# Second-layer-norm scale and bias chain on Pool with its use on ScalarE, plus the placing of pair scores in the TensorE attention loop

A Trainium2 kernel in raw Bass, reviewed for correctness before it was run.

## The reference

~~~python
import numpy as np
import jax
import jax.numpy as jnp
def _softmax(x, axis=-1):
    return jax.nn.softmax(x, axis=axis)
def _gelu(x):
    return jax.nn.gelu(x, approximate=True)
def _silu(x):
    return jax.nn.silu(x)
def _sigmoid(x):
    return jax.nn.sigmoid(x)
def _layernorm(x, axis=-1, eps=1e-05):
    m = jnp.mean(x, axis=axis, keepdims=True)
    v = jnp.var(x, axis=axis, keepdims=True)
    return (x - m) / jnp.sqrt(v + eps)
def _scatter_add(tgt, idx, src, axis=0):
    return tgt.at[idx].add(src)
def _segment_sum(src, seg, n):
    return jax.ops.segment_sum(src, seg, n)
kernel_name = 'mk_lm_tower_d1_tok_ids512_r4_c87c1f'
def setup_inputs(seed: int=0):
    np.random.seed(seed)
    _w = jnp.asarray
    def _rec_inputs():
        import jax
        import jax.numpy as jnp
        _rk = jax.random.key(seed)
        x = jax.random.randint(jax.random.fold_in(_rk, 1), (2, 2048), 0, 50257, jnp.int32)
        return x
    x = _rec_inputs()
    def _L0_tok_setup():
        import jax, jax.numpy as jnp
        import numpy as np
        D_MODEL = 128
        VOCAB = 50257
        BATCH = 8
        SEQ = 512
        def _positional_encoding(seq_len, d_model, dtype):
            pos = jnp.arange(1, seq_len + 1, dtype=jnp.float32)[:, None]
            i = jnp.arange(d_model)
            exponent = jnp.where(i % 2 == 0, i, i + 1).astype(jnp.float32) / d_model
            angle = pos / 10000.0 ** exponent
            pe = jnp.where(i % 2 == 0, jnp.cos(angle), jnp.sin(angle))
            return pe.astype(dtype)
        key = jax.random.key(seed)
        k1, k2, k3 = jax.random.split(key, 3)
        x = jax.random.randint(k1, (BATCH, SEQ), 0, VOCAB)
        W = jax.random.normal(k2, (D_MODEL, VOCAB), dtype=jnp.float32) * 0.02
        b = jax.random.normal(k3, (D_MODEL,), dtype=jnp.float32) * 0.02
        return {'x': x, 'W': W, 'b': b}
    _L0_tok_all = _L0_tok_setup()
    _L0_tok_in = {k: v for k, v in _L0_tok_all.items() if k in ('W', 'b')}
    del _L0_tok_all
    def _L0_attn_setup():
        import jax, jax.numpy as jnp
        import numpy as np
        EPS = 1e-08
        def _cum_mean(t):
            n = t.shape[-1]
            denom = jnp.arange(1, n + 1, dtype=t.dtype)
            return jnp.cumsum(t, axis=-1) / denom
        key = jax.random.key(seed)
        ks = jax.random.split(key, 4)
        b, n, dim, h = (2, 512, 128, 8)
        x = jax.random.normal(ks[0], (b, n, dim), dtype=jnp.float32)
        w_qkv = jax.random.normal(ks[1], (dim, 3 * dim), dtype=jnp.float32) * dim ** (-0.5)
        w_out = jax.random.normal(ks[2], (dim, dim), dtype=jnp.float32) * dim ** (-0.5)
        b_out = jnp.zeros((dim,), dtype=jnp.float32)
        norm_g = jnp.ones((1, h, 1, 1), dtype=jnp.float32)
        norm_b = jnp.zeros((1, h, 1, 1), dtype=jnp.float32)
        return {'x': x, 'w_qkv': w_qkv, 'w_out': w_out, 'b_out': b_out, 'norm_g': norm_g, 'norm_b': norm_b}
    _L0_attn_all = _L0_attn_setup()
    _L0_attn_in = {k: v for k, v in _L0_attn_all.items() if k in ('w_qkv', 'w_out', 'b_out', 'norm_g', 'norm_b')}
    del _L0_attn_all
    def _L0_ffn_setup():
        import jax, jax.numpy as jnp
        import numpy as np
        B, N, DIM = (1, 512, 128)
        DH, H = (64, 8)
        E, FF = (8, 512)
        def _layernorm(x, g, b, eps=1e-05):
            mu = jnp.mean(x, axis=-1, keepdims=True)
            var = jnp.mean(jnp.square(x - mu), axis=-1, keepdims=True)
            return (x - mu) * jax.lax.rsqrt(var + eps) * g + b
        def _l2norm(x, eps=1e-12):
            return x / jnp.sqrt(jnp.sum(jnp.square(x), axis=-1, keepdims=True) + eps)
        key = jax.random.key(seed)
        ks = jax.random.split(key, 12)
        g = lambda k, shape: jax.random.normal(k, shape, jnp.float32) * 0.02
        return {'x': jax.random.normal(ks[0], (B, N, DIM), jnp.float32), 'ln_g': jnp.ones((DIM,), jnp.float32), 'ln_b': jnp.zeros((DIM,), jnp.float32), 'Wq': g(ks[1], (DIM, DIM)), 'Wk': g(ks[2], (DIM, DIM)), 'Wv': g(ks[3], (DIM, DIM)), 'Wo': g(ks[4], (DIM, DIM)), 'qn_g': jnp.ones((DH,), jnp.float32), 'kn_g': jnp.ones((DH,), jnp.float32), 'gate_W': g(ks[5], (DIM, E)), 'gate_b': jnp.zeros((E,), jnp.float32), 'W1': g(ks[6], (E, DIM, FF)), 'b1': jnp.zeros((E, FF), jnp.float32), 'W2': g(ks[7], (E, FF, DIM)), 'b2': jnp.zeros((E, DIM), jnp.float32)}
    _L0_ffn_all = _L0_ffn_setup()
    _L0_ffn_in = {k: v for k, v in _L0_ffn_all.items() if k in ('ln_g', 'ln_b', 'Wq', 'Wk', 'Wv', 'Wo', 'qn_g', 'kn_g', 'gate_W', 'gate_b', 'W1', 'b1', 'W2', 'b2')}
    del _L0_ffn_all
    return {'x': x, 'L0_tok_W': _L0_tok_in['W'], 'L0_tok_b': _L0_tok_in['b'], 'L0_attn_w_qkv': _L0_attn_in['w_qkv'], 'L0_attn_w_out': _L0_attn_in['w_out'], 'L0_attn_b_out': _L0_attn_in['b_out'], 'L0_attn_norm_g': _L0_attn_in['norm_g'], 'L0_attn_norm_b': _L0_attn_in['norm_b'], 'L0_ffn_ln_g': _L0_ffn_in['ln_g'], 'L0_ffn_ln_b': _L0_ffn_in['ln_b'], 'L0_ffn_Wq': _L0_ffn_in['Wq'], 'L0_ffn_Wk': _L0_ffn_in['Wk'], 'L0_ffn_Wv': _L0_ffn_in['Wv'], 'L0_ffn_Wo': _L0_ffn_in['Wo'], 'L0_ffn_qn_g': _L0_ffn_in['qn_g'], 'L0_ffn_kn_g': _L0_ffn_in['kn_g'], 'L0_ffn_gate_W': _L0_ffn_in['gate_W'], 'L0_ffn_gate_b': _L0_ffn_in['gate_b'], 'L0_ffn_W1': _L0_ffn_in['W1'], 'L0_ffn_b1': _L0_ffn_in['b1'], 'L0_ffn_W2': _L0_ffn_in['W2'], 'L0_ffn_b2': _L0_ffn_in['b2']}
def reference(x, L0_tok_W, L0_tok_b, L0_attn_w_qkv, L0_attn_w_out, L0_attn_b_out, L0_attn_norm_g, L0_attn_norm_b, L0_ffn_ln_g, L0_ffn_ln_b, L0_ffn_Wq, L0_ffn_Wk, L0_ffn_Wv, L0_ffn_Wo, L0_ffn_qn_g, L0_ffn_kn_g, L0_ffn_gate_W, L0_ffn_gate_b, L0_ffn_W1, L0_ffn_b1, L0_ffn_W2, L0_ffn_b2):
    import jax
    import jax.numpy as jnp
    def _L0_tok_ref(x, W, b):
        import jax, jax.numpy as jnp
        import numpy as np
        D_MODEL = 128
        VOCAB = 50257
        BATCH = 8
        SEQ = 512
        def _positional_encoding(seq_len, d_model, dtype):
            pos = jnp.arange(1, seq_len + 1, dtype=jnp.float32)[:, None]
            i = jnp.arange(d_model)
            exponent = jnp.where(i % 2 == 0, i, i + 1).astype(jnp.float32) / d_model
            angle = pos / 10000.0 ** exponent
            pe = jnp.where(i % 2 == 0, jnp.cos(angle), jnp.sin(angle))
            return pe.astype(dtype)
        emb = jnp.take(W.T, x, axis=0) + b
        pe = _positional_encoding(x.shape[1], W.shape[0], emb.dtype)
        return emb + pe[None, :, :]
    def _L0_attn_ref(x, w_qkv, w_out, b_out, norm_g, norm_b):
        import jax, jax.numpy as jnp
        import numpy as np
        EPS = 1e-08
        def _cum_mean(t):
            n = t.shape[-1]
            denom = jnp.arange(1, n + 1, dtype=t.dtype)
            return jnp.cumsum(t, axis=-1) / denom
        b, n, dim = x.shape
        h = norm_g.shape[1]
        d = dim // h
        scale = dim ** (-0.5)
        qkv = (x @ w_qkv).reshape(b, n, 3, h, d).transpose(2, 0, 3, 1, 4)
        q, k, v = (qkv[0], qkv[1], qkv[2])
        dots = jnp.einsum('bhid,bhjd->bhij', q, k) * scale
        causal_mask = jnp.triu(jnp.ones((n, n), dtype=bool), k=1)
        dots = jnp.where(causal_mask, 0.0, dots)
        mu = jnp.diagonal(_cum_mean(dots), axis1=-2, axis2=-1)[..., None]
        t = dots - mu
        s = jnp.diagonal(_cum_mean(t * t), axis1=-2, axis2=-1)[..., None]
        normed = t * jax.lax.rsqrt(s + EPS)
        attn = normed * norm_g + norm_b
        attn = jnp.where(causal_mask, 0.0, attn)
        out = jnp.einsum('bhij,bhjd->bhid', attn, v)
        out = out.transpose(0, 2, 1, 3).reshape(b, n, dim)
        return out @ w_out + b_out
    def _L0_ffn_ref(x, ln_g, ln_b, Wq, Wk, Wv, Wo, qn_g, kn_g, gate_W, gate_b, W1, b1, W2, b2):
        import jax, jax.numpy as jnp
        import numpy as np
        B, N, DIM = (1, 512, 128)
        DH, H = (64, 8)
        E, FF = (8, 512)
        def _layernorm(x, g, b, eps=1e-05):
            mu = jnp.mean(x, axis=-1, keepdims=True)
            var = jnp.mean(jnp.square(x - mu), axis=-1, keepdims=True)
            return (x - mu) * jax.lax.rsqrt(var + eps) * g + b
        def _l2norm(x, eps=1e-12):
            return x / jnp.sqrt(jnp.sum(jnp.square(x), axis=-1, keepdims=True) + eps)
        b, n, d = x.shape
        dh = qn_g.shape[0]
        h = d // dh
        hx = _layernorm(x, ln_g, ln_b)
        q = (hx @ Wq).reshape(b, n, h, dh).transpose(0, 2, 1, 3)
        k = (hx @ Wk).reshape(b, n, h, dh).transpose(0, 2, 1, 3)
        v = (hx @ Wv).reshape(b, n, h, dh).transpose(0, 2, 1, 3)
        scale = jnp.sqrt(jnp.float32(dh))
        q = _l2norm(q) * scale * qn_g
        k = _l2norm(k) * scale * kn_g
        scores = jnp.einsum('bhqd,bhkd->bhqk', q, k) * dh ** (-0.5)
        causal = jnp.tril(jnp.ones((n, n), bool))
        scores = jnp.where(causal, scores, jnp.finfo(scores.dtype).min)
        attn = jax.nn.softmax(scores, axis=-1)
        o = jnp.einsum('bhqk,bhkd->bhqd', attn, v)
        y = o.transpose(0, 2, 1, 3).reshape(b, n, d) @ Wo
        gate = jax.nn.softmax(y @ gate_W + gate_b, axis=-1)
        hid = jax.nn.gelu(jnp.einsum('bnd,edf->bnef', y, W1) + b1)
        eo = jnp.einsum('bnef,efd->bned', hid, W2) + b2
        out = jnp.einsum('bned,bne->bnd', eo, gate)
        return out
    h = _L0_tok_ref(x, L0_tok_W, L0_tok_b)
    h = h + _L0_attn_ref(_layernorm(h, axis=-1), L0_attn_w_qkv, L0_attn_w_out, L0_attn_b_out, L0_attn_norm_g, L0_attn_norm_b)
    h = h + _L0_ffn_ref(_layernorm(h, axis=-1), L0_ffn_ln_g, L0_ffn_ln_b, L0_ffn_Wq, L0_ffn_Wk, L0_ffn_Wv, L0_ffn_Wo, L0_ffn_qn_g, L0_ffn_kn_g, L0_ffn_gate_W, L0_ffn_gate_b, L0_ffn_W1, L0_ffn_b1, L0_ffn_W2, L0_ffn_b2)
    return h
_drawn_inputs = setup_inputs
def setup_inputs(seed=0):
    import zlib
    import numpy as np
    out = dict(_drawn_inputs(seed))
    spreads = {'L0_attn_b_out': (0.0, 2.0),
     'L0_attn_norm_g': (1.0, 0.2),
     'L0_attn_norm_b': (0.0, 0.1),
     'L0_ffn_ln_g': (1.0, 0.6),
     'L0_ffn_ln_b': (0.0, 0.8),
     'L0_ffn_qn_g': (1.0, 0.6),
     'L0_ffn_kn_g': (1.0, 0.6),
     'L0_ffn_gate_b': (0.0, 2.0),
     'L0_ffn_b1': (0.0, 2.0),
     'L0_ffn_b2': (0.0, 2.0)}
    factors = {'L0_ffn_Wq': 8.0,
     'L0_ffn_Wk': 8.0,
     'L0_ffn_Wv': 8.0,
     'L0_ffn_Wo': 8.0,
     'L0_ffn_gate_W': 8.0,
     'L0_ffn_W1': 8.0,
     'L0_ffn_W2': 8.0}
    for name, (base, spread) in spreads.items():
        noise = np.random.default_rng([zlib.crc32(name.encode()), seed]).standard_normal(out[name].shape)
        drawn = base * np.exp(spread * noise) if base else spread * noise
        out[name] = jnp.asarray(drawn.astype(out[name].dtype))
    for name, factor in factors.items():
        out[name] = (out[name] * factor).astype(out[name].dtype)
    return out
~~~

## The kernel before

This version passed the check below.

Parts that the change does not touch are left out, as marked.

~~~python
from contextlib import ExitStack
import numpy as np
import concourse.bass as bass
from concourse import mybir
F32 = mybir.dt.float32
F16 = mybir.dt.float16
I32 = mybir.dt.int32
ALU = mybir.AluOpType
ACT = mybir.ActivationFunctionType
AX = mybir.AxisListType.X
P = 128
B, N, D = 2, 2048, 128
NT = N // P
T = B * NT
HA, DA = 8, 16
HS, DS = 2, 64
E, FF = 8, 512
FT = FF // P
NQ = N // 512
CH = 512
LN_EPS = 1e-5
DOT_EPS = 1e-8 * D
L2_EPS = 1e-12
NEG = -60000.0
WS = 64.0
VW = 2 * DS + 1
XW = 2 * DA + 2
C_ID, C_U, C_L, C_LAST, C_ROW, C_HEAD, C_INV, C_POS = 0, 128, 256, 384, 512, 516, 524, 540
C_END = C_POS + NT * D
R_TB, R_BO, R_GB, R_NG, R_NB = 0, 128, 256, 264, 272
R_END = 280
K_LG, K_LB, K_QG, K_KG, K_B1 = 0, 1, 2, 3, 4
K_END = K_B1 + E * FT
def tower(nc, ids, emb_rows, consts, consts16, rows, cols, w_qkv, w_out, w_sm, w_o, w_gate, w12_rows, b2, out):
    with ExitStack() as ctx:
        def sb(name, shape, dt=F32):
            return ctx.enter_context(nc.sbuf_tensor(name, shape, dt))
        def sem(name):
            return ctx.enter_context(nc.semaphore(name))
# ... lines 40 to 109 left out
        mv2 = sb("mv2", [P, NT, B, 2])
        rr = sb("rr", [P, NT, 4, B])
        x2_all = sb("x2", [P, 2, B, D])
        hxT_all = sb("hxT", [P, 2, B, P])
# ... lines 114 to 121 left out
        def late(n, dt=F32):
            piece = room[:, later[0]:later[0] + n]
            later[0] += n
            assert later[0] <= 8448
            return piece.bitcast(F16) if dt == F16 else piece
        p32 = late(QR * CH).rearrange("p (i t) -> p i t", t=CH)
        phi = late(PR * CH // 2, F16).rearrange("p (i t) -> p i t", t=CH)
# ... lines 129 to 144 left out
        ps = ctx.enter_context(nc.psum_tensor("ps", [P, 8, 512], F32))
        names = """load_c load_a load_w load_s load_stage load_stage1 whigh_ready wlow_ready setup stats veps
            rstd hb_ready xn_ready xnT_ps xn0_sb xsT_sb x0_link qkT_ps qkT_sb qkv_ps qkv_sb dt_ps
            dt_sb sq_act sq_dve state_ps sgc_ready sg_ready x_ps var_ready r_ready gr_ready grmu_ready coef ao_ready aoT_ps
            aoT_sb pr_ps h1_ready attn0 attnT0_ps attnT0_sb front_link core_link direct_link pos_ready stats2
            st2_link agg2 rr_ready x2_ready x2T_ps hxT_sb qkv2_ps sqqk ss_ready rn_ready qkn_ready
            vhi_ready vlo_ready qkd_ps hi_ready lo_ready sm_ps sm_used max_link mneg mrow_ps mrow_sb s_ps
            s_used p_ready phi_dve plo_pool plo_dve pv_done o_link o_used oT_ps oT_sb y_ps yhi_ready ylo_ready
            lg_ps lg_link lg_ready eg_ready gate_ready gT_ps gT_sb b2_ps h2_ready hid_ps hid_ready hhi_ready
            hlo_even hlo_odd neg2 eps_set x_sb v_link ao_link w2_done eo_used stored"""
        S = {name: sem(name) for name in names.split()}
        GATHERED = [sem(f"gathered{c}") for c in range(NT)]
        NPIECE = 2 * E * FF // 512
        NEARLY = 13
        SUMS = [xall[i][:, :, D:].rearrange("p b (h w) -> p b h w", w=XW) for i in range(2)]
        V1 = [xall[i][:, :, 0:D] for i in range(2)]
        STAGED = ["load_stage", "load_stage1"]
        QB = [1, 6]
        RING = 4
        HBANK = [0, 1, 2, 3]
        EBANK = [4, 6]
        LAST = B * NQ - 1
        NEXP = B * NQ * E
        ds = bass.ds
        WAT = {c: [n for n in range(NEARLY) if n + 1 == c] for c in range(NT)}
# ... lines 170 to 203 left out
        def _(pool):
            g = nc.gpsimd
            pool.wait_ge(S["load_c"], 16)
            def gather(t0, t1):
                for t in range(t0, t1):
# ... lines 209 to 211 left out
            gather(0, B)
            g.memset(mhalf[:], -0.5).then_inc(S["setup"], 1)
            g.memset(ln_eps, LN_EPS).then_inc(S["setup"], 1)
            gather(B, 2 * B)
            pool.wait_ge(S["setup"], 2)
            def front(c, par):
                pool.wait_ge(S["stats"], c + 1)
                g.tensor_tensor(rs[par][:], mv[par][:, :, 1], ln_eps, ALU.add).then_inc(S["veps"], 1)
                pool.wait_ge(S["veps"], c + 1)
                g.tensor_tensor(rs[par][:], rs[par][:], mhalf[:, 0:B], ALU.pow).then_inc(S["rstd"], 1)
            def out_bias(c):
                pool.wait_ge(S["xn_ready"], c + 1)
                g.tensor_tensor(h_all[:, ds(2 * c, 2), :], h_all[:, ds(2 * c, 2), :],
                                row[:, R_BO:R_BO + D].unsqueeze(1).to_broadcast([P, B, D]),
                                ALU.add).then_inc(S["hb_ready"], 1)
            def state_add(c):
                for b in range(B):
                    pool.wait_ge(S["sgc_ready"], 2 * c + b + 1)
                    g.tensor_tensor(sg[:, b], sg[:, b], sgc[:, b], ALU.add).then_inc(S["sg_ready"], 1)
            def coefs(c):
                pool.wait_ge(S["var_ready"], c + 1)
                g.tensor_tensor(sm[:, 4], sm[:, 3], mhalf[:].rearrange("p (b h) -> p b h", b=B),
                                ALU.pow).then_inc(S["r_ready"], 1)
                pool.wait_ge(S["r_ready"], c + 1)
                g.tensor_tensor(sm[:, 5], sm[:, 4], row[:, R_NG:R_NG + HA].unsqueeze(1).to_broadcast([P, B, HA]),
                                ALU.mult).then_inc(S["gr_ready"], 1)
                pool.wait_ge(S["gr_ready"], c + 1)
                g.tensor_tensor(sm[:, 6], sm[:, 5], sm[:, 0], ALU.mult).then_inc(S["grmu_ready"], 1)
                pool.wait_ge(S["grmu_ready"], c + 1)
                g.tensor_tensor(sm[:, 7], row[:, R_NB:R_NB + HA].unsqueeze(1).to_broadcast([P, B, HA]), sm[:, 6],
                                ALU.subtract).then_inc(S["coef"], 1)
            def last_coefs(b):
                n = NT + b
                pool.wait_ge(S["var_ready"], NT)
                g.tensor_tensor(sm[:, 4, b], sm[:, 3, b], mhalf[:, 0:HA], ALU.pow).then_inc(S["r_ready"], 1)
                pool.wait_ge(S["r_ready"], n)
                g.tensor_tensor(sm[:, 5, b], sm[:, 4, b], row[:, R_NG:R_NG + HA], ALU.mult).then_inc(S["gr_ready"], 1)
                pool.wait_ge(S["gr_ready"], n)
                g.tensor_tensor(sm[:, 6, b], sm[:, 5, b], sm[:, 0, b], ALU.mult).then_inc(S["grmu_ready"], 1)
                pool.wait_ge(S["grmu_ready"], n)
                g.tensor_tensor(sm[:, 7, b], row[:, R_NB:R_NB + HA], sm[:, 6, b], ALU.subtract).then_inc(S["coef"], 1)
            def weights_low(n):
                piece = w12[:, 4 * n:4 * n + 4]
                pool.wait_ge(S["whigh_ready"], n + 1)
                g.tensor_tensor(piece[:, :, 1, :], scaled[n % 2].rearrange("p (w d) -> p w d", d=D),
                                piece[:, :, 0, :], ALU.subtract).then_inc(S["wlow_ready"], 1)
            def both_norms(c):
                pool.wait_ge(S["stats2"], c + 1)
                g.tensor_tensor(rr[:, c, 1], rr[:, c, 0], mhalf[:, 0:B], ALU.pow).then_inc(S["neg2"], 1)
                pool.wait_ge(S["neg2"], c + 1)
                g.tensor_tensor(rr[:, c, 3], rr[:, c, 1], rr[:, c, 2], ALU.mult).then_inc(S["rr_ready"], 1)
            front(0, 0)
            gather(4, 6)
            for i in range(2):
                g.memset(kv[i][:, :, :, 2 * DA:2 * DA + 1], 1.0).then_inc(S["setup"], 1)
                g.memset(kv[i][:, :, :, 2 * DA + 1:], 0.0).then_inc(S["setup"], 1)
            g.memset(sg[:], 0.0).then_inc(S["setup"], 1)
            front(1, 1)
            g.memset(v16[:, :, :, DS:DS + 1], 1.0).then_inc(S["setup"], 1)
            g.memset(mpad[:], 0.0).then_inc(S["setup"], 1)
            pool.wait_ge(S["setup"], 9)
            pool.wait_ge(S["load_a"], 32)
            out_bias(0)
            out_bias(1)
            gather(6, 16)
            coefs(0)
            state_add(0)
            front(2, 0)
            def step_a(c, nxt, more=2, tail=True):
                if c >= 3:
                    both_norms(c - 3)
                if tail:
                    coefs(c - 1)
                state_add(c)
                if more >= 2:
                    front(c + 2, 1 - nxt)
                if more:
                    out_bias(c + 1)
                for n in WAT[c - 1]:
                    weights_low(n)
                if 16 + 2 * c <= T:
                    gather(14 + 2 * c, 16 + 2 * c)
            step_a(1, 0, tail=False)
            for c in range(2, NT - 2, 2):
                for u in range(2):
                    step_a(c + u, 1 - u)
            def l2_factors(c):
                par = c % 2
                pool.wait_ge(S["ss_ready"], c + 1)
                g.tensor_tensor(ss[:, par, 1], ss[:, par, 0], mhalf[:, 0:8], ALU.pow).then_inc(S["rn_ready"], 1)
            both_norms(NT - 5)
            coefs(NT - 3)
            state_add(NT - 2)
            for n in WAT[NT - 3]:
                weights_low(n)
            g.memset(qk2[:, :, DS:], L2_EPS).then_inc(S["eps_set"], 1)
            out_bias(NT - 1)
            both_norms(NT - 4)
            coefs(NT - 2)
            l2_factors(0)
            both_norms(NT - 3)
            for c in range(NT):
                if c + 1 < NT:
                    l2_factors(c + 1)
                if c in (1, 2):
                    last_coefs(c - 1)
                if c == 3:
                    both_norms(NT - 2)
                if c == 8:
                    both_norms(NT - 1)
            def low_y(m):
                pool.wait_ge(S["yhi_ready"], m + 1)
                g.tensor_tensor(ylo[:, m * CH:(m + 1) * CH], y32, yhi[:, m * CH:(m + 1) * CH],
                                ALU.subtract).then_inc(S["ylo_ready"], 1)
            for s in range(NSTEP + LAG):
                for i in (2 * s, 2 * s + 1):
                    if s < NSTEP and on_pool(i):
                        lo = STEPS[s][2] * P
                        pool.wait_ge(S["p_ready"], copies(i))
                        if i >= PR:
                            pool.wait_ge(S["pv_done"], i - PR + 1)
                        g.tensor_tensor(plo[:, i % PR, lo:], p32[:, i % QR, lo:], phi[:, i % PR, lo:], ALU.subtract
                                        ).then_inc(S["plo_pool"], 1)
                for m in range(LAST):
                    if s == YAT[m] + 3:
                        low_y(m)
            weights_low(NEARLY)
            weights_low(NEARLY + 1)
            low_y(LAST)
            weights_low(NEARLY + 2)
        @block.scalar
        def _(act):
# ... lines 344 to 352 left out
            def queries_keys(c, par, first=False):
                act.wait_ge(S["qkT_ps"], c + 1)
                if not first:
                    a.copy(kT[par].rearrange("p b t -> p (b t)"), ps[:, 1, B * P:])
                spread = ps[:, 1, B * P:] if first else ps[:, 1, 0:B * P]
                for z in range(4):
                    a.activation(qv[par][:, z].rearrange("p b t -> p (b t)"), spread,
                                 ACT.Copy, scale=cst[:, C_ROW + z:C_ROW + z + 1])
                a.copy(qT[par].rearrange("p b t -> p (b t)"), ps[:, 1, 0:B * P]).then_inc(S["qkT_sb"], 1)
            def rows_out(c, par, b, read=True):
                act.wait_ge(S["qkv_ps"], 2 * c + b + 1)
                if read and b == 0:
                    act.wait_ge(S["var_ready"], c - 1)
                a.copy(qk[par][:, b], ps[:, 2, 0:2 * D])
                a.copy(kv[par][:, b, :, 0:2 * DA].rearrange("p h (a e) -> p a h e", e=DA),
                       ps[:, 2, D:3 * D].rearrange("p (a h e) -> p a h e", a=2, e=DA)).then_inc(S["qkv_sb"], 1)
            def sums_out(c, cur, b, first=False, read=True):
                act.wait_ge(S["x_ps"], 2 * c + b + 1)
                if first:
                    a.copy(V1[cur][:, b], ps[:, 5 + b, 0:D])
                    a.copy(SUMS[cur][:, b, :, DA:2 * DA],
                           ps[:, 5 + b, D:D + HA * XW].rearrange("p (h w) -> p h w", w=XW)[:, :, DA:2 * DA]
                           ).then_inc(S["x_sb"], 1)
                else:
                    if read and b == 0:
                        act.wait_ge(S["ao_ready"], c - 1)
                    a.copy(xall[cur][:, b], ps[:, 5 + b, 0:D + HA * XW]).then_inc(S["x_sb"], 1)
# ... lines 380 to 382 left out
            def weights_high(n):
                act.wait_ge(S[STAGED[n % 2]], 16 * (n // 2 + 1))
                raw = stage[n % 2] if n < NEARLY else late_stage[n % 2]
                a.activation(w12[:, 4 * n:4 * n + 4, 0, :], raw.rearrange("p (w d) -> p w d", d=D),
                             ACT.Copy, scale=WS)
# ... lines 388 to 397 left out
            for b in range(B):
                if b == 0:
# ... lines 400 to 403 left out
                    act.wait_ge(S["sq_act"], 1)
                else:
                    act.wait_ge(S["sq_dve"], 1)
                act.wait_ge(S["attnT0_ps"], b + 1)
# ... lines 408 to 433 left out
            def squares(c):
                q = QB[c % 2]
                act.wait_ge(S["qkv2_ps"], c + 1)
                if c:
                    act.wait_ge(S["ss_ready"], c)
                else:
                    act.wait_ge(S["wlow_ready"], NEARLY - 1)
                a.activation(qk2[:, :, 0:DS].rearrange("p (b g) e -> p b g e", b=B),
                             ps[:, q:q + B, 0:2 * D].rearrange("p b (g e) -> p b g e", e=DS), ACT.Square
                             ).then_inc(S["sqqk"], 1)
                a.copy(v16[:, 2 * c:2 * c + B, :, 0:DS],
                       ps[:, q:q + B, 2 * D:3 * D].rearrange("p b (h d) -> p b h d", h=HS)).then_inc(S["vhi_ready"], 1)
            def high_qk(c):
                act.wait_ge(S["qkd_ps"], c + 1)
                bank = t_bank(c)
                a.activation(chunk(qh, c), ps[:, bank, 0:2 * P].rearrange("p (b t) -> p b t", b=B),
                             ACT.Copy, scale=qkg8[:])
                a.activation(chunk(kh, c), ps[:, bank, 2 * P:].rearrange("p (b t) -> p b t", b=B),
                             ACT.Copy, scale=col[:, K_KG:K_KG + 1]).then_inc(S["hi_ready"], 1)
            normed_T(0)
            squares(0)
            normed_T(1)
            for b in range(B):
                sums_out(NT - 1, 1, b)
            ao_out(NT - 2)
            squares(1)
            normed_T(2)
            def normed2(c):
                act.wait_ge(S["rr_ready"], c + 1)
                act.wait_ge(S["x2T_ps"], c - 1)
                for b in range(B):
                    last = a.activation(x2[c % 2][:, b], h_all[:, 2 * c + b, :], ACT.Identity,
                                        bias=rr[:, c, 3, b:b + 1], scale=rr[:, c, 1, b:b + 1])
                last.then_inc(S["x2_ready"], 1)
            def step_b(c):
                if c and c + 3 < NT:
                    normed_T(c + 3)
                if c + 2 < NT:
                    squares(c + 2)
                high_qk(c)
                if c == 4:
                    ao_out(NT - 1)
                if c == 0:
                    normed_T(3)
                if c + 4 < NT:
                    normed2(c + 4)
            normed2(3)
            for c in range(BTAIL):
                step_b(c)
            def max_row(it):
                act.wait_ge(S["mrow_ps"], it + 1)
                a.copy(qm[:, it % 2], ps[:, 5, :]).then_inc(S["mrow_sb"], 1)
            def out_part(m, j):
                if j == 1:
                    act.wait_ge(S["oT_ps"], m + 1)
                    a.copy(oT, ps[:, 5, :]).then_inc(S["oT_sb"], 1)
                if j == 2:
                    act.wait_ge(S["y_ps"], m + 1)
                    if m:
                        act.wait_ge(S["ylo_ready"], m)
                    a.copy(y32, ps[:, 5, :])
                    a.copy(yhi[:, m * CH:(m + 1) * CH], ps[:, 5, :]).then_inc(S["yhi_ready"], 1)
                if j == 3:
                    act.wait_ge(S["lg_ready"], m + 1)
                    a.activation(gt[:, 1], gt[:, 0], ACT.Exp).then_inc(S["eg_ready"], 1)
                if j == 4:
                    act.wait_ge(S["gT_ps"], m + 1)
                    a.activation(gT[:], ps[0:4 * E, 5, 0:P], ACT.Copy, scale=WS).then_inc(S["gT_sb"], 1)
            max_row(0)
            for s in range(NSTEP + LAG + 6):
                if s < NSTEP:
                    lo = STEPS[s][2] * P
                    for i in (2 * s, 2 * s + 1):
# ... lines 507 to 525 left out
            for n in range(NEXP):
                for f in range(FT):
                    k = n % E * FT + f
                    act.wait_ge(S["hid_ps"], n * FT + f + 1)
                    act.wait_ge(S["hlo_even" if f % 2 == 0 else "hlo_odd"], 2 * n + f // 2 + 1)
                    a.activation(hid[:, f], ps[:, HBANK[f], :], ACT.Gelu_apprx_tanh,
                                 bias=col[:, K_B1 + k:K_B1 + k + 1], scale=1.0 / WS).then_inc(S["hid_ready"], 1)
# ... lines 533 to 537 left out
        def _(dve):
            v = nc.vector
            for i, (name, size) in enumerate([("hid_ready", RING), ("w2_done", RING), ("hlo_even", 2), ("hlo_odd", 2),
                                              ("eo_used", 8)]):
                v.memset(credit[:, i:i + 1], 0.0).then_inc(S[name], size)
            def token_bias(c0, c1):
                v.tensor_tensor(pos[:, c0:c1], pos[:, c0:c1], row[:, R_TB:R_TB + D].unsqueeze(1).to_broadcast([P, c1 - c0, D]),
                                ALU.add).then_inc(S["pos_ready"], 1)
            dve.wait_ge(S["load_a"], 32)
# ... lines 547 to 563 left out
            def normed(c, par):
                dve.wait_ge(S["rstd"], c + 1)
                dve.wait_ge(S["stats"], c + 1)
                for b in range(B):
                    last = v.tensor_scalar(xn[par][:, b], h_all[:, ds(2 * c + b, 1), :].rearrange("p a d -> p (a d)"),
                                           mv[par][:, b, 0:1], rs[par][:, b:b + 1], ALU.subtract, ALU.mult)
                last.then_inc(S["xn_ready"], 1)
            def state_out(c, b, first=False):
# ... lines 572 to 574 left out
                v.tensor_tensor(sgc[:, b].rearrange("p (h w) -> p h w", w=XW),
                                ps[:, 7, 0:HA * XW].rearrange("p (h w) -> p h w", w=XW),
                                head.unsqueeze(2).to_broadcast([P, HA, XW]), ALU.mult).then_inc(S["sgc_ready"], 1)
            def h1_out(c):
                dve.wait_ge(S["pr_ps"], c + 1)
# ... lines 580 to 589 left out
            dve.wait_ge(S["x0_link"], 1)
            v.tensor_scalar(x0[:], x0[:], -1.0 / P, None, ALU.mult).then_inc(S["x0_link"], 1)
            normed(1, 1)
            dve.wait_ge(S["load_w"], 64)
            v.tensor_scalar(qkg8[:], col[:, K_QG:K_QG + 1], float(DS) ** 0.5, None, ALU.mult).then_inc(S["pos_ready"], 1)
            token_bias(2, NT)
            dve.wait_ge(S["pos_ready"], 3)
# ... lines 597 to 604 left out
            for b in range(B):
                bank = (3, 6)[b]
                dve.wait_ge(S["dt_ps"], b + 1)
                v.tensor_tensor(dtm[:, b], ps[:, bank:bank + 2, :].rearrange("p z (h j) -> p (z h) j", j=P), low_h,
                                ALU.mult).then_inc(S["dt_sb"], 1)
            for b in range(B):
                dve.wait_ge(S["dt_sb"], b + 1)
                link(v.tensor_reduce(sm[:, 1, b], dtm[:, b], AX, ALU.add))
                link(v.tensor_scalar(sm[:, 0, b], sm[:, 1, b], inv0, None, ALU.mult))
                for h in range(HA):
                    last = v.scalar_tensor_tensor(dtm[:, b, h], dtm[:, b, h], sm[:, 0, b, h:h + 1], lower,
                                                  ALU.subtract, ALU.mult)
                last.then_inc(S["attn0"], 1)
            dve.wait_ge(S["attn0"], 2)
            v.tensor_tensor(sq[:, 1], dtm[:, 1], dtm[:, 1], ALU.mult).then_inc(S["sq_dve"], 1)
            dve.wait_ge(S["sq_dve"], 1)
            link(v.tensor_reduce(sm[:, 1, 1], sq[:, 1], AX, ALU.add))
            dve.wait_ge(S["sq_act"], 1)
            v.tensor_scalar(sm[:, 3], sm[:, 1], inv0, DOT_EPS, ALU.mult, ALU.add).then_inc(S["var_ready"], 1)
            for b in range(B):
                state_out(0, b, first=True)
            def outputs(c, cur, first=False):
                dve.wait_ge(S["coef"], c + 1 if c < NT - 1 else NT + 1)
                dve.wait_ge(S["x_sb"], 2 * c + 2)
                if not first:
                    dve.wait_ge(S["aoT_ps"], c)
                shift = row[:, R_NB:R_NB + HA].unsqueeze(1).to_broadcast([P, B, HA]) if first else sm[:, 7]
                v.tensor_tensor(ao.rearrange("p b (h e) -> p b h e", e=DA), SUMS[cur][:, :, :, DA:2 * DA],
                                sm[:, 5].unsqueeze(3).to_broadcast([P, B, HA, DA]), ALU.mult)
# ... lines 634 to 639 left out
            def variances(c, cur):
                k = 4 * (c - 1)
                dve.wait_ge(S["x_sb"], 2 * c + 2)
                v.tensor_tensor(prod.rearrange("p b (h e) -> p b h e", e=DA), SUMS[cur][:, :, :, 0:DA],
                                qk[cur][:, :, 0:D].rearrange("p b (h e) -> p b h e", e=DA), ALU.mult).then_inc(S["core_link"], 1)
                inv = cst[:, ds(C_INV + c, 1)]
                v.tensor_scalar(sm[:, 0].unsqueeze(3), SUMS[cur][:, :, :, 2 * DA:2 * DA + 1], inv, None, ALU.mult
# ... lines 647 to 650 left out
                dve.wait_ge(S["core_link"], k + 2)
                v.tensor_tensor(sm[:, 2], sm[:, 0], sm[:, 0], ALU.mult).then_inc(S["core_link"], 1)
                dve.wait_ge(S["core_link"], k + 4)
                v.scalar_tensor_tensor(sm[:, 1], ab[:], inv, sm[:, 2], ALU.mult, ALU.subtract
# ... lines 655 to 657 left out
            def masked(c, b):
                dve.wait_ge(S["dt_ps"], 2 * c + b + 1)
                dve.wait_ge(S["x_ps"], 2 * c + b - 1)
                v.tensor_tensor(dtm[:, b], ps[:, 3:5, :].rearrange("p z (h j) -> p (z h) j", j=P),
                                upper.unsqueeze(1).to_broadcast([P, HA, P]), ALU.mult).then_inc(S["dt_sb"], 1)
            def stats2(c):
                par = c % 2
# ... lines 665 to 673 left out
                v.tensor_scalar(rr[:, c, 0], mv2[:, c, :, 1], 1.0 + LN_EPS, LN_EPS * LN_EPS, ALU.mult, ALU.add)
                v.tensor_scalar(rr[:, c, 2], mv2[:, c, :, 0], -1.0, None, ALU.mult).then_inc(S["stats2"], 1)
            def step_a(c, nxt, more=2, first=False):
                cur = 1 - nxt
# ... lines 678 to 694 left out
            for c in range(2, NT - 2, 2):
                for u in range(2):
                    step_a(c + u, 1 - u)
            def normed2(c):
                par = c % 2
                dve.wait_ge(S["rr_ready"], c + 1)
                for b in range(B):
                    last = v.tensor_scalar(x2[par][:, b], h_all[:, 2 * c + b, :],
# ... lines 703 to 716 left out
            def unit_qk(c):
# ... lines 718 to 721 left out
                v.tensor_tensor(qkn[:].rearrange("p b (g e) -> p b g e", e=DS),
                                ps[:, q:q + B, 0:4 * DS].rearrange("p b (g e) -> p b g e", e=DS),
                                ss[:, c % 2, 1].rearrange("p (b g) -> p b g", b=B).unsqueeze(3)
                                .to_broadcast([P, B, 4, DS]), ALU.mult).then_inc(S["qkn_ready"], 1)
            def low_qk(c):
                bank = t_bank(c)
# ... lines 728 to 803 left out
            def out_part(m, j):
# ... lines 805 to 814 left out
                if j == 4:
# ... lines 816 to 820 left out
                    v.scalar_tensor_tensor(gs[:, m], gt[:, 1], 1.0 / WS, gl[:, 2].unsqueeze(2).to_broadcast([P, 4, E]),
                                           ALU.mult, ALU.mult).then_inc(S["gate_ready"], 1)
                if j == 5:
                    dve.wait_ge(S["b2_ps"], m + 1)
# ... lines 825 to 827 left out
            def head_out(it):
# ... lines 829 to 834 left out
                v.tensor_tensor(och[:].rearrange("p r (h d) -> p h r d", h=HS), o[:, :, :, 0:DS],
                                rl[:].unsqueeze(3).to_broadcast([P, HS, 4, DS]), ALU.mult).then_inc(S["o_used"], 1)
            for s in range(NSTEP + LAG + 8):
                if s == 0:
# ... lines 839 to 871 left out
            def add_rows(n, r):
# ... lines 873 to 880 left out
                v.scalar_tensor_tensor(hr, ps[:, EBANK[n % 2], r * D:(r + 1) * D], gs[:, m, r, n % E:n % E + 1], hr,
                                       ALU.mult, ALU.add).then_inc(S["eo_used"], 1)
            def halves(n, f):
                s = n * FT + f
# ... lines 885 to 891 left out
                v.tensor_tensor(hlo[:, f], hid[:, f], hhi[:, f], ALU.subtract
                                ).then_inc(S["hlo_even" if f % 2 == 0 else "hlo_odd"], 1)
            for n in range(NEXP):
                for f in range(FT):
# ... lines 896 to 901 left out
        def _(pe):
# ... lines 903 to 1104 left out
            def row_scores(r, h):
                if (r, h) == (0, 0):
                    pe.wait_ge(S["hi_ready"], 4)
                else:
                    pe.wait_ge(S["sm_used"], 2 * r + h)
                half, w = slice(h * DS, (h + 1) * DS), (r + 1) * P
# ... lines 1111 to 1115 left out
            def lone_scores(it, r, kb, w, k, h):
# ... lines 1117 to 1120 left out
                if g < 10:
                    pe.wait_ge(S["lo_ready"], NT - 1)
                else:
                    pe.wait_ge(S["sm_used"], g - 1)
                if it == 2 and (r, kb) == (0, 0):
                    pe.wait_ge(S["hi_ready"], NT)
                last = mm(ps[:, 3 + g % 2, 0:w], qh[half, q:q + P], kh[half, at:at + w], stop=kb < c)
# ... lines 1128 to 1131 left out
                guard = S["sm_used"], g + 1
            def pair_scores(it, r, kb, w, k):
                nonlocal guard
                c, b = ITEMS[it]
# ... lines 1136 to 1160 left out
            def scores(s):
# ... lines 1162 to 1175 left out
                for still, moving in ((kh, qh), (kl, qh), (kh, ql)):
                    for h in range(HS):
                        half = slice(h * DS, (h + 1) * DS)
                        mm(ps[:, (2 * s + h) % 3, lo:], still[half, at:at + P], moving[half, q0 + lo:q0 + CH],
                           start=still is kh and moving is qh, stop=False)
                if diag:
                    for z in range(2):
# ... lines 1183 to 1222 left out
                    bank5 = S["h2_ready"], m + 1
            def values(s, h):
                it, kt, r0, diag = STEPS[s]
                b = ITEMS[it][1]
                first = s in FIRST
                if s == 0 and h == 0:
                    pe.wait_ge(S["lo_ready"], NT)
                if first and it and h == 0:
                    pe.wait_ge(S["o_used"], it)
                i = 2 * s + h
                pe.wait_ge(S[low_sem(i)], low_count(i))
                vt = v16[:, 2 * kt + b, h, :]
                for r in range(r0, 4):
                    o = ps[:, 6 + h, r * (DS + 1):(r + 1) * (DS + 1)]
                    mm(o, phi[:, i % PR, r * P:(r + 1) * P], vt[:, 0:DS + 1], start=first and r == 0)
                    mm(o[:, 0:DS], phi[:, i % PR, r * P:(r + 1) * P], vt[:, DS + 1:], start=False)
                    last = mm(o, plo[:, i % PR, r * P:(r + 1) * P], vt[:, 0:DS + 1], start=False)
                last.then_inc(S["pv_done"], 1)
            max_row(0)
            for s in range(NSTEP + LAG + 6):
                if s < NSTEP:
                    scores(s)
                if s < 2:
                    unit_T(NT - 2 + s)
                lone = [(*part, h) for part in MSLOT.get(s, ()) if part[0] in ALONE for h in range(HS)]
                pairs = [part for part in MSLOT.get(s, ()) if part[0] not in ALONE]
                assert not (lone and pairs)
                for part in lone[:1]:
                    lone_scores(*part)
                for part in pairs[:-1]:
                    pair_scores(*part)
                if s in RAT:
                    max_row(RAT[s])
                if LAG <= s < NSTEP + LAG:
                    values(s - LAG, 0)
                for part in lone[1:2]:
                    lone_scores(*part)
                if LAG <= s < NSTEP + LAG:
                    values(s - LAG, 1)
                for part in lone[2:]:
                    lone_scores(*part)
                for m in range(LAST):
                    if s - YAT[m] in PE_Y:
                        out_part(m, PE_Y.index(s - YAT[m]) + 1)
                for part in pairs[-1:]:
                    pair_scores(*part)
            pe.wait_ge(S["wlow_ready"], NEARLY)
            pe.wait_ge(S["s_used"], 2 * NSTEP)
            pe.wait_ge(S["sm_used"], NMAX)
            pe.wait_ge(S["o_used"], len(ITEMS))
            def up(n, f):
                pe.wait_ge(S["hid_ready"], n * FT + f + 1)
                if n % E == 0 and f == 0:
                    pe.wait_ge(S["ylo_ready"], n // E + 1)
                w = n % E * FT + f
                y = slice(n // E * CH, (n // E + 1) * CH)
                o = ps[:, HBANK[f], :]
                mm(o, w12[:, w, 0, :], yhi[:, y], stop=False)
                mm(o, w12[:, w, 0, :], ylo[:, y], start=False, stop=False)
                mm(o, w12[:, w, 1, :], yhi[:, y], start=False).then_inc(S["hid_ps"], 1)
            def down(n, f):
                pe.wait_ge(S["hlo_even" if f % 2 == 0 else "hlo_odd"], 2 * n + f // 2 + 1 + 2)
                if f == 0:
                    pe.wait_ge(S["eo_used"], 4 * n + 4)
                    if NEARLY - E <= n < E:
                        pe.wait_ge(S["wlow_ready"], E + n + 1)
                w = E * FT + n % E * FT + f
                for r in range(4):
                    o = ps[:, EBANK[n % 2], r * D:(r + 1) * D]
                    hi, lo = hhi[:, f, r * P:(r + 1) * P], hlo[:, f, r * P:(r + 1) * P]
                    mm(o, hi, w12[:, w, 0, :], start=(f == 0 and r == 0), stop=False)
                    mm(o, hi, w12[:, w, 1, :], start=False, stop=False)
                    last = mm(o, lo, w12[:, w, 0, :], start=False, stop=f == FT - 1)
# ... lines 1296 to 1307 left out
ALONE = (1, 2)
def plan():
# ... lines 1310 to 1312 left out
    for it, (c, b) in enumerate(items):
        first.append(len(steps))
        steps += [(it, 4 * c + d, d, True) for d in range(4)] + [(it, kt, 0, False) for kt in range(4 * c)]
        if it:
            for kb in range(c + 1):
                for r in range(4):
                    parts.append((it, r, kb, CH if kb < c else (r + 1) * P, k))
                    k += HS if it in ALONE else 1
    due = [None, 2, 6] + [f - 3 for f in first[3:]]
    mslot, done, credit = {}, 0, 0.0
    for s in range(1, len(steps)):
        left = [(sum(p[0] <= it for p in parts) - done, due[it] - s) for it in range(1, len(items)) if due[it] >= s]
        credit += max((n / (d + 1) for n, d in left), default=0)
        count = max([int(credit + 1e-6)] + [n - 2 * d for n, d in left])
        for part in parts[done:done + count]:
            mslot.setdefault(s, []).append(part)
        done, credit = done + count, max(credit - count, 0)
    assert done == len(parts)
    for it in range(1, len(items)):
        assert max(s for s, ps in mslot.items() for p in ps if p[0] == it) <= due[it]
    rat = {first[it] - 1: it for it in range(1, len(items))}
    o_at = [e - 1 + LAG for e in first[1:] + [len(steps)]]
    y_at = []
    for m in range(len(items)):
        y_at.append(max(o_at[m], y_at[-1] + 9) if m else o_at[0])
    return items, steps, first, mslot, rat, o_at, y_at
BTAIL = NT - 2
NWARM = 4
PR, QR = 6, 6
WLATE = [2, 7, 13]
LAG = 2
K16 = 8
PE_Y, ACT_Y, DVE_Y = [1, 2, 3, 7, 8], [1, 2, 4, 7], [3, 5, 9]
ITEMS, STEPS, FIRST, MSLOT, RAT, OAT, YAT = plan()
NSTEP = len(STEPS)
NMAX = 8 + sum(HS if part[0] in ALONE else 1 for parts in MSLOT.values() for part in parts)
PE_AT, ACT_AT, DVE_AT = [1, 6, 11, 18, 23], [5, 10, 16, 22], [12, 16, 24]
def chunk(x, c):
    return x[:].rearrange("p (b t) -> p b t", b=B)[:, :, c * P:(c + 1) * P]
def t_bank(c):
    return 6 if c == NT - 1 else 3 + c % 2
def x2_bank(c):
    return {0: 1, 1: 7, 2: 5}.get(c, 0)
def on_pool(i):
    s = i // 2
    if s >= NSTEP - 18:
        return i % 2 == 0
    return i % 2 == 0 or len(MSLOT.get(s, ())) != 1 or s < 16 or s % 2 == 0
def rounded(i):
    return i >= 2 * (NSTEP - 18) and i % 2 == 1
def copies(i):
    return sum(not rounded(j) for j in range(i + 1))
def low_sem(i):
    return "plo_pool" if on_pool(i) else "plo_dve"
def low_count(i):
    return sum(on_pool(j) == on_pool(i) for j in range(i + 1))
def constants():
    c = np.zeros((P, C_END), np.float32)
    i = np.arange(P)
# ... lines 1372 to 1395 left out
def kernel(**inputs):
# ... lines 1397 to 1403 left out
    cols = np.concatenate([a["L0_ffn_ln_g"][:, None], a["L0_ffn_ln_b"][:, None],
                           np.tile(a["L0_ffn_qn_g"], 2)[:, None], np.tile(a["L0_ffn_kn_g"], 2)[:, None],
# ... lines 1406 to 1426 left out
    args = [nc.dram_tensor(k, v.shape, _mybir.dt.from_np(v.dtype), kind="ExternalInput").ap()
            for k, v in arrays.items()]
    args.append(nc.dram_tensor("out", (B * N, D), F32, kind="ExternalOutput").ap())
# ... lines 1430 to 1433 left out
~~~

## The change

The change shortens the Pool work that sits between `stats2` and the normalised rows. `both_norms` now only raises the variance to -1/2 and signals `rr_ready`. The product with the negated mean, which only the ScalarE form of `normed2` needs, is done for several chunks at once in `mean_parts` and signalled on `neg2`. ScalarE issues `normed2(c + 4)` at the head of each step after step 0 so that TensorE gets its rows sooner, and TensorE splits the pair scores of a step around the value products, with a different split from step `CLOSE` on.

~~~diff
--- before.py
+++ after.py
@@ -256,11 +256,12 @@
                 g.tensor_tensor(piece[:, :, 1, :], scaled[n % 2].rearrange("p (w d) -> p w d", d=D),
                                 piece[:, :, 0, :], ALU.subtract).then_inc(S["wlow_ready"], 1)
             def both_norms(c):
                 pool.wait_ge(S["stats2"], c + 1)
-                g.tensor_tensor(rr[:, c, 1], rr[:, c, 0], mhalf[:, 0:B], ALU.pow).then_inc(S["neg2"], 1)
-                pool.wait_ge(S["neg2"], c + 1)
-                g.tensor_tensor(rr[:, c, 3], rr[:, c, 1], rr[:, c, 2], ALU.mult).then_inc(S["rr_ready"], 1)
+                g.tensor_tensor(rr[:, c, 1], rr[:, c, 0], mhalf[:, 0:B], ALU.pow).then_inc(S["rr_ready"], 1)
+            def mean_parts(c0, c1):
+                pool.wait_ge(S["rr_ready"], c1)
+                g.tensor_tensor(rr[:, c0:c1, 3], rr[:, c0:c1, 1], rr[:, c0:c1, 2], ALU.mult).then_inc(S["neg2"], c1 - c0)
             front(0, 0)
             gather(4, 6)
             for i in range(2):
                 g.memset(kv[i][:, :, :, 2 * DA:2 * DA + 1], 1.0).then_inc(S["setup"], 1)
@@ -308,12 +309,15 @@
             out_bias(NT - 1)
             both_norms(NT - 4)
             coefs(NT - 2)
             l2_factors(0)
+            mean_parts(3, 7)
             both_norms(NT - 3)
             for c in range(NT):
                 if c + 1 < NT:
                     l2_factors(c + 1)
+                if c in (0, 4, 8):
+                    mean_parts(7 + c, min(11 + c, NT))
                 if c in (1, 2):
                     last_coefs(c - 1)
                 if c == 3:
                     both_norms(NT - 2)
@@ -458,15 +462,17 @@
             ao_out(NT - 2)
             squares(1)
             normed_T(2)
             def normed2(c):
-                act.wait_ge(S["rr_ready"], c + 1)
+                act.wait_ge(S["neg2"], c - 2)
                 act.wait_ge(S["x2T_ps"], c - 1)
                 for b in range(B):
                     last = a.activation(x2[c % 2][:, b], h_all[:, 2 * c + b, :], ACT.Identity,
                                         bias=rr[:, c, 3, b:b + 1], scale=rr[:, c, 1, b:b + 1])
                 last.then_inc(S["x2_ready"], 1)
             def step_b(c):
+                if c and c + 4 < NT:
+                    normed2(c + 4)
                 if c and c + 3 < NT:
                     normed_T(c + 3)
                 if c + 2 < NT:
                     squares(c + 2)
@@ -474,10 +480,9 @@
                 if c == 4:
                     ao_out(NT - 1)
                 if c == 0:
                     normed_T(3)
-                if c + 4 < NT:
-                    normed2(c + 4)
+                    normed2(4)
             normed2(3)
             for c in range(BTAIL):
                 step_b(c)
             def max_row(it):
@@ -1246,11 +1251,12 @@
                     unit_T(NT - 2 + s)
                 lone = [(*part, h) for part in MSLOT.get(s, ()) if part[0] in ALONE for h in range(HS)]
                 pairs = [part for part in MSLOT.get(s, ()) if part[0] not in ALONE]
                 assert not (lone and pairs)
+                closing = min(len(pairs), 1) if s >= CLOSE else len(pairs) // 2
                 for part in lone[:1]:
                     lone_scores(*part)
-                for part in pairs[:-1]:
+                for part in pairs[:len(pairs) - closing]:
                     pair_scores(*part)
                 if s in RAT:
                     max_row(RAT[s])
                 if LAG <= s < NSTEP + LAG:
@@ -1260,13 +1266,17 @@
                 if LAG <= s < NSTEP + LAG:
                     values(s - LAG, 1)
                 for part in lone[2:]:
                     lone_scores(*part)
+                if s < CLOSE:
+                    for part in pairs[len(pairs) - closing:]:
+                        pair_scores(*part)
                 for m in range(LAST):
                     if s - YAT[m] in PE_Y:
                         out_part(m, PE_Y.index(s - YAT[m]) + 1)
-                for part in pairs[-1:]:
-                    pair_scores(*part)
+                if s >= CLOSE:
+                    for part in pairs[len(pairs) - closing:]:
+                        pair_scores(*part)
             pe.wait_ge(S["wlow_ready"], NEARLY)
             pe.wait_ge(S["s_used"], 2 * NSTEP)
             pe.wait_ge(S["sm_used"], NMAX)
             pe.wait_ge(S["o_used"], len(ITEMS))
@@ -1340,8 +1350,9 @@
 NWARM = 4
 PR, QR = 6, 6
 WLATE = [2, 7, 13]
 LAG = 2
+CLOSE = 36
 K16 = 8
 PE_Y, ACT_Y, DVE_Y = [1, 2, 3, 7, 8], [1, 2, 4, 7], [3, 5, 9]
 ITEMS, STEPS, FIRST, MSLOT, RAT, OAT, YAT = plan()
 NSTEP = len(STEPS)
~~~

## The check

The check is the build for the chip, then a run in the instruction-level simulator with its race detector on. The run must end, and the outputs must be finite and agree with the reference within bounds. The ways it can end:

A. it passes
B. a data race: two accesses to the same memory (SBUF, PSUM or DRAM) that nothing orders, a PSUM bank conflict among them
C. a semaphore race: a wait that different increments can meet, or an increment or clear that is not ordered with a wait and can change what the wait sees
D. deadlock or hang: instructions wait on each other for ever, whether the build finds the cycle, the simulator stops, or the run times out
E. NaN or inf turns up in an output or on the way
F. wrong values: finite, but they differ from the reference by more than the check allows
G. a read of memory that was never written or still holds another tile's data, or an access out of bounds
H. the build refuses the kernel: no space, an operand or instruction that the hardware rules do not allow, or a check of the builder such as low-precision accumulation
I. the chip stops the program with an error

## The review, before the run

**Pool: `rr_ready` and `neg2`, the riskiest part.** NT is 2048 // 128 = 16. `rr_ready` now rises by one for each `both_norms(c)`, at the pow. `mean_parts(c0, c1)` begins with `pool.wait_ge(S["rr_ready"], c1)`, so the pows for chunks 0 to c1-1 must already stand earlier in Pool's own stream.

Pool's calls in program order:
- `step_a` runs for c = 1 to 13 and calls `both_norms(c - 3)` from c = 3, so chunks 0 to 10 are done and `rr_ready` is 11.
- `both_norms(NT - 5)` and `both_norms(NT - 4)` bring it to 13.
- `mean_parts(3, 7)` needs 7, which is met, and `neg2` becomes 4.
- `both_norms(NT - 3)` brings it to 14.
- Loop c = 0: `mean_parts(7, 11)` needs 11, which is met, and `neg2` becomes 8.
- Loop c = 3: `both_norms(NT - 2)` brings it to 15.
- Loop c = 4: `mean_parts(11, 15)` needs 15, which is met, and `neg2` becomes 12.
- Loop c = 8: `mean_parts(7 + c, min(11 + c, NT))` is `mean_parts(15, 16)` and needs 16. `rr_ready` is 15.

The sixteenth increment comes from `both_norms(NT - 1)` under `if c == 8:`. That statement stands below the new `if c in (0, 4, 8):` in the same loop body. Pool therefore waits for an increment that its own later instruction must make. In the visible code only `both_norms` raises `rr_ready`, and the earlier version's wait of c + 1 fits exactly one increment per chunk. No other engine can release the wait.

**What follows from it.** Pool never reaches `l2_factors(10)`, so `rn_ready` stops at 10 and the q/k normalisation of chunk 10 has no factors. ScalarE's `normed2(15)` waits for `neg2` of 13 and it stays at 12. TensorE cannot finish the chunks, and the run cannot end.

**ScalarE `normed2`.** Its wait `neg2 >= c - 2` matches an origin at chunk 3: chunk 3 needs 1, chunk 7 needs 5, chunk 11 needs 9, and chunk 15 needs 13. The total of 4 + 4 + 4 + 1 is 13, so the counts are right; only the placing of the last batch is wrong. Chunks 0 to 2 are never given slot 3, and ScalarE starts at `normed2(3)`.

**Earlier cross-engine waits.** `normed2(3)` now waits behind `l2_factors(0)`. That needs `squares(0)`, which ScalarE issued before. `mean_parts(7, 11)` stands behind `l2_factors(1)`, which needs `squares(1)`, also issued before `normed2(3)`. `mean_parts(11, 15)` stands behind `l2_factors(5)`, which needs `squares(5)` in `step_b(3)`; the `normed2(7)` ahead of it needs only `neg2` of 5. No cycle is found before loop c = 8.

**Memory order.** `mean_parts` reads `rr[:, c, 1]` behind the wait on `rr_ready`. It reads `rr[:, c, 2]` behind Pool's earlier wait on `stats2`. ScalarE reads slots 1 and 3 behind `neg2`. `x2[c % 2]` is still guarded by `x2T_ps >= c - 1`. DVE's `normed2` waits on `rr_ready` for slot 1. These are safe.

**Shapes and increments.** `rr[:, c0:c1, 3]` is [P, 4, 2] or [P, 1, 2] on all three operands. Increments above one by a compute instruction already occur in the `credit` memsets. The pow and multiply compute the same values as before.

**TensorE split.** `pairs[:len(pairs) - closing]` and `pairs[len(pairs) - closing:]` cover every pair once and in order, for zero pairs too, and only one closing branch runs per step. From step 36 the old order is kept. Bank use in `pair_scores` is not fully visible, so the moved half carries some risk, but the loop over score steps comes after the point where Pool stops.

The place that deserves the least trust is `mean_parts(7 + c, min(11 + c, NT))` at c = 8, ahead of `both_norms(NT - 1)`.

A 1%, B 1%, C 1%, D 95%, E 0.3%, F 0.7%, G 0.3%, H 0.5%, I 0.2%

Forecast: D

## The result

The version deadlocked.

~~~text
DeadlockException: Deadlock detected!
simulate(): machine quiescent with 17 timeline(s) still parked — deadlock:
  core 0 I-1632: parked on SemWait { wait: SyncWait { sync_type: semaphore, id: 154, ant_name: Some("qkv2_ps"), wait_mode: sem_ge_imm, wait_value: Some(13), wait_reg: None }, receive_overhead_ns: 4 }
  core 0 I-4485: parked on SemWait { wait: SyncWait { sync_type: semaphore, id: 157, ant_name: Some("rn_ready"), wait_mode: sem_ge_imm, wait_value: Some(11), wait_reg: None }, receive_overhead_ns: 11 }
  core 0 I-625: parked on SemWait { wait: SyncWait { sync_type: semaphore, id: 150, ant_name: Some("rr_ready"), wait_mode: sem_ge_imm, wait_value: Some(16), wait_reg: None }, receive_overhead_ns: 35 }
  core 0 I-627: parked on DeviceAcquire { device: Engine { engine: Pool, component: WAIT_STAGE }, role: OTHER, parts: DeviceParts { mask: 65535, mode: 0 } }
  core 0 I-629: parked on DeviceAcquire { device: Engine { engine: Pool, component: WAIT_STAGE }, role: OTHER, parts: DeviceParts { mask: 65535, mode: 0 } }
  core 0 I-631: parked on DeviceAcquire { device: Engine { engine: Pool, component: WAIT_STAGE }, role: OTHER, parts: DeviceParts { mask: 65535, mode: 0 } }
  core 0 I-633: parked on DeviceAcquire { device: Engine { engine: Pool, component: WAIT_STAGE }, role: OTHER, parts: DeviceParts { mask: 65535, mode: 0 } }
  core 0 I-635: parked on DeviceAcquire { device: Engine { engine: Pool, component: WAIT_STAGE }, role: OTHER, parts: DeviceParts { mask: 65535, mode: 0 } }
  core 0 I-637: parked on DeviceAcquire { device: Engine { engine: Pool, component: WAIT_STAGE }, role: OTHER, parts: DeviceParts { mask: 65535, mode: 0 } }
  core 0 I-639: parked on DeviceAcquire { device: Engine { engine: Pool, component: WAIT_STAGE }, role: OTHER, parts: DeviceParts { mask: 65535, mode: 0 } }
  core 0 I-641: parked on DeviceAcquire { device: Engine { engine: Pool, component: WAIT_STAGE }, role: OTHER, parts: DeviceParts { mask: 65535, mode: 0 } }
  core 0 I-649: parked on DeviceAcquire { device: Engine { engine: Pool, component: ISSUE_QUEUE }, role: OTHER, parts: DeviceParts { mask: 65535, mode: 0 } }
  core 0 I-8024: parked on SemWait { wait: SyncWait { sync_type: semaphore, id: 158, ant_name: Some("qkn_ready"), wait_mode: sem_ge_imm, wait_value: Some(11), wait_reg: None }, receive_overhead_ns: 12 }
  core 0 I-91: parked on SemWait { wait: SyncWait { sync_type: semaphore, id: 154, ant_name: Some("qkv2_ps"), wait_mode: sem_ge_imm, wait_value: Some(16), wait_reg: None }, receive_overhead_ns: 0 
~~~

## The repair

A later version passed the same check. Against the failing version:

~~~diff
--- before.py
+++ after.py
@@ -309,20 +309,20 @@
             out_bias(NT - 1)
             both_norms(NT - 4)
             coefs(NT - 2)
             l2_factors(0)
             mean_parts(3, 7)
             both_norms(NT - 3)
             for c in range(NT):
                 if c + 1 < NT:
                     l2_factors(c + 1)
-                if c in (0, 4, 8):
-                    mean_parts(7 + c, min(11 + c, NT))
+                if c in (0, 4, 9):
+                    mean_parts(*{0: (7, 11), 4: (11, 15), 9: (15, 16)}[c])
                 if c in (1, 2):
                     last_coefs(c - 1)
                 if c == 3:
                     both_norms(NT - 2)
                 if c == 8:
                     both_norms(NT - 1)
             def low_y(m):
                 pool.wait_ge(S["yhi_ready"], m + 1)
                 g.tensor_tensor(ylo[:, m * CH:(m + 1) * CH], y32, yhi[:, m * CH:(m + 1) * CH],
~~~

## Why

**The fault.** Two statements in one loop body of Pool stand in the wrong order:

- `if c in (0, 4, 8):` calls `mean_parts(7 + c, min(11 + c, NT))`.
- Further down, `if c == 8:` calls `both_norms(NT - 1)`.

With NT = 16 the call at c = 8 is `mean_parts(15, 16)`. It opens with `pool.wait_ge(S["rr_ready"], c1)`, a wait for 16. In the printed code only `both_norms` raises `rr_ready`, by one for each chunk.

**The count in Pool's program order.**

- `step_a` calls `both_norms` for chunks 0 to 10, which gives 11.
- `both_norms(NT - 5)` and `both_norms(NT - 4)` bring it to 13.
- `both_norms(NT - 3)` brings it to 14.
- `both_norms(NT - 2)` in trip 3 brings it to 15.
- `both_norms(NT - 1)` would bring it to 16, but it stands after the wait, in the same trip 8.

The waiter comes first in code order and the holder comes later on the same engine. Pool waits for its own later instruction.

The three earlier batches are met when Pool comes to them. `mean_parts(3, 7)` needs 7 at a count of 13, `mean_parts(7, 11)` needs 11 at a count of 14, and `mean_parts(11, 15)` needs 15 at a count of 15. Only the last batch closes a chunk whose pow is not yet issued.

**The tool's message.** I-625 is parked on `rr_ready` with `wait_value: Some(16)`. The instructions from I-627 to I-641 stand behind Pool's `WAIT_STAGE`, and I-649 behind its `ISSUE_QUEUE`.

The other semaphore waits that the message lists fit as consequences. Trip 8 issued `l2_factors(9)`, so `rn_ready` reached 10. `l2_factors(10)` belongs to trip 9, and I-4485 waits for `rn_ready` of 11. I-8024 waits for `qkn_ready` of 11, the signal that `unit_qk(10)` would give. I-1632 waits for `qkv2_ps` of 13, the value that `squares(12)` in `step_b(10)` waits for.

The message does not name the engines of these three. The TensorE lines that raise `qkv2_ps` are left out, so that link is a fit and not a proof. So is the place of I-91, which waits for `qkv2_ps` of 16.

**The repair.** The tuple becomes `(0, 4, 9)`, and the ranges are written out as `{0: (7, 11), 4: (11, 15), 9: (15, 16)}`. For c = 0 and 4 these are the old ranges. The whole effect is that `mean_parts(15, 16)` moves from trip 8 to trip 9, behind `both_norms(NT - 1)`. The wait for 16 then follows all sixteen increments.

This is a cure: the wait stays and still orders the read of `rr[:, c0:c1, 1]` behind the pow. The move is not too late for the consumer. `normed2(15)` is issued in `step_b(11)` and needs `neg2` of 13. Compared with trip 8, the new place adds `l2_factors(10)` ahead of it, hence `squares(10)`, which ScalarE issues in `step_b(8)`, and `both_norms(NT - 1)`, whose pow the batch reads.

The old expression no longer fits, because `7 + c` at c = 9 would give 16 in place of 15. Putting the `both_norms(NT - 1)` block above `mean_parts` in trip 8 should serve as well (not run).

**What has no part in it.** The `CLOSE` split of the pair scores, the earlier place of `normed2` on ScalarE and its wait `c - 2` are all unchanged in the version that passed.

## On a chip

It would hang on a chip too, since Pool's instruction stream holds the wait ahead of the only instruction that can release it, and no other engine raises `rr_ready` in the printed code. This rests on the code and on the Trainium skill's page "Debugging Trainium Hangs", which lists an unsatisfiable semaphore wait among the causes of a hang that ends in an execution timeout; no chip run is shown.

## The review in hindsight

The review named the fault and the letter. The step that decided it was the tally of `rr_ready` in Pool's program order, carried to the last batch: "`rr_ready` is 15" at the wait for 16, with the sixteenth increment "below the new `if c in (0, 4, 8):` in the same loop body". Its prediction that `rn_ready` stops at 10 agrees with the parked wait for 11.

One consequence does not fit the message: "ScalarE's `normed2(15)` waits for `neg2` of 13 and it stays at 12." The two counts are right, but that call is in `step_b(11)` and seems not to have been reached. `squares(12)` in `step_b(10)` comes before it and needs `qkv2_ps` of 13, which is a parked wait in the message; none of the listed waits is on `neg2`. On this reading ScalarE stops at `squares(12)`, before `normed2(15)`. The forecast does not depend on this.

## What to carry to other kernels

When single waits are merged into a batch, the batch waits for its last member, so find every producer that is on the waiting engine in that engine's program order and check that the last one stands above the batch wait. Count the last, shorter batch by itself: here three batches were met and only the remainder `(15, 16)` was not. In a loop body with several `if c == ...` blocks, the order of the blocks within one trip is part of the synchronisation.
